# Four layers of attention with routed and shared experts over 2048 tokens

A Trainium2 kernel in raw Bass, and a series of changes to it. Each change is traced through the code, then its result is given.

The kernel is written as one instruction stream per engine, with named semaphores in `Z` ordering the streams and DMA semaphores such as `back` and `put` ordering the transfers. The 2048 tokens lie in `x` as 16 tiles of 128, taken in four groups, and `walk` places each engine's pieces (statistics, scaling, transposes, queries, attention tiles, routing) at numbered steps of a software pipeline. PE writes transposes, scores and products into eight PSUM banks, Scalar copies and applies activations, Vector does the maxima, subtractions, normalisation and table building, and Pool computes inverse roots and issues the indirect scatters. After each layer's walk the experts run over rows gathered from DRAM, and Vector's `combine` adds the weighted returned rows into `x`. The shared-expert parts of layers 0 and 2 start in the layer's own walk and, for layer 2, run on into the walk of layer 3.

## The inputs

The reference program's inputs, by name, type and shape:

~~~text
x: float32 [4, 512, 128]
ctx_1024: float32 [4, 32, 128]
mask_Bx1xSxS2_ik1: int32 [4, 1, 512, 32]
g_xattn: float32 [4]
g_ffn: float32 [4]
L0_xattn_Wq: float32 [128, 128]
L0_xattn_bq: float32 [128]
L0_xattn_Wk: float32 [128, 128]
L0_xattn_bk: float32 [128]
L0_xattn_Wv: float32 [128, 128]
L0_xattn_bv: float32 [128]
L0_xattn_Wo: float32 [128, 128]
L0_xattn_bo: float32 [128]
L0_ffn_ln_scale: float32 [128]
L0_ffn_ln_bias: float32 [128]
L0_ffn_gate_w: float32 [8, 128]
L0_ffn_Wg: float32 [8, 128, 256]
L0_ffn_Wu: float32 [8, 128, 256]
L0_ffn_Wd: float32 [8, 256, 128]
L0_ffn_sWg: float32 [128, 256]
L0_ffn_sWu: float32 [128, 256]
L0_ffn_sWd: float32 [256, 128]
L1_xattn_ln1_g: float32 [128]
L1_xattn_ln1_b: float32 [128]
L1_xattn_ln2_g: float32 [128]
L1_xattn_ln2_b: float32 [128]
L1_xattn_Wq: float32 [128, 128]
L1_xattn_Wk: float32 [128, 128]
L1_xattn_Wv: float32 [128, 128]
L1_xattn_Wfc: float32 [128, 128]
L1_ffn_router_w: float32 [128, 8]
L1_ffn_w1: float32 [8, 128, 512]
L1_ffn_w2: float32 [8, 512, 128]
L1_ffn_bias: float32 [1, 1, 128]
L2_xattn_Wv: float32 [8, 8]
L2_xattn_Wk: float32 [8, 8]
L2_xattn_Wq: float32 [8, 8]
L2_xattn_Wout: float32 [128, 128]
L2_xattn_bout: float32 [128]
L2_ffn_router_w: float32 [8, 128]
L2_ffn_expert_bias: float32 [8]
L2_ffn_w1: float32 [8, 256, 128]
L2_ffn_w3: float32 [8, 256, 128]
L2_ffn_w2: float32 [8, 128, 256]
L2_ffn_sw1: float32 [2, 256, 128]
L2_ffn_sw3: float32 [2, 256, 128]
L2_ffn_sw2: float32 [2, 128, 256]
L3_xattn_Wq: float32 [128, 128]
L3_xattn_bq: float32 [128]
L3_xattn_Wv: float32 [128, 128]
L3_xattn_bv: float32 [128]
L3_ffn_Wr: float32 [128, 8]
L3_ffn_W1: float32 [8, 128, 512]
L3_ffn_b1: float32 [8, 512]
L3_ffn_W2: float32 [8, 512, 128]
L3_ffn_b2: float32 [8, 128]
~~~

## The kernel

This version passes the check below. Parts that the changes do not touch are left out, as marked.

~~~python
import concourse.bass as bass
from concourse import mybir
from contextlib import ExitStack
F32 = mybir.dt.float32
BF16 = mybir.dt.bfloat16
I32 = mybir.dt.int32
U32 = mybir.dt.uint32
ALU = mybir.AluOpType
ACT = mybir.ActivationFunctionType
AX = mybir.AxisListType
P = 128
B, S, D, KEYS = 4, 512, 128, 32
TOK = B * S
NTILE = TOK // P
NG = B
GT = S // P
HEADS, HD = 16, 8
HC = P // KEYS
NC = HEADS // HC
VW = HC * HD + HC
E = 8
EPS = 1e-5
LAYERS = 4
TOPK = [2, 2, 2, 1]
WIDE = 512
FC = [2, 4, 2, 4]
CAP = TOK // E
SEG = 2 * E
REGION = TOK + P
ROW = P + 1
NOWHERE = 2 * TOK
TILES = [(k * TOK + E * (P - 1)) // P for k in TOPK]
TILES[1] = SEG * CAP // P
MAXT = max(TILES)
RING = 4
WARM_UP = 18
TURN = 2 * RING
HEAD = RING + 2
def flamingo(nc, x_d, ctx_d, mask_d, cols_d, rows_d, attnw_d, small_d, w1_d, w2_d, b1_d, b2_d, out_d):
    ctx = ExitStack()
    with ctx:
        def sb(name, shape, dt=F32):
            return ctx.enter_context(nc.sbuf_tensor(name, shape, dt))
        def sem(name):
            return ctx.enter_context(nc.semaphore(name))
# ... lines 46 to 142 left out
        region0 = sb("region0", [P, E])
        limit = sb("limit", [P, 2, E])
        row_base = [sb(f"row_base{i}", [P, 2, E], BF16) for i in range(2)]
        slot128 = sb("slot128", [P, NTILE])
        part = sb("part", [P, 1])
        upper = sb("upper", [P, E, E])
        seg_at = sb("seg_at", [P, TILES[1]])
        zeros = sb("zeros", [P, ROW])
        unused = sb("unused", [P, 1])
        bank = [ctx.enter_context(nc.psum_tensor(f"bank{i}", [P, 512], F32)) for i in range(8)]
        slots = nc.dram_tensor("slots", [E * REGION, ROW], F32, kind="Internal").ap()
        slots1 = nc.dram_tensor("slots1", [SEG * CAP, ROW], F32, kind="Internal").ap()
        result = nc.dram_tensor("result", [2 * TOK, D], F32, kind="Internal").ap()
        C = {n: cols[:, i:i + 1] for i, n in enumerate(
            ["bq0", "bk0", "ln1_g", "ln1_b", "ln2_g", "ln2_b", "ffn_g", "ffn_b", "bq3", "bv3"])}
        router = [cols[:, 10 + E * l:10 + E * (l + 1)] for l in range(LAYERS)]
        R = {n: i * P for i, n in enumerate(["bv0", "bo0", "bo2", "bv3", "ffn1"])}
        ebias = rows[:, 5 * P:5 * P + E]
        gates = rows[:, 5 * P + E:5 * P + E + 8]
        WQ = [attnw[:, 0, :], attnw[:, 4, :], blockw[:, 0, :], attnw[:, 9, :]]
        WK = [attnw[:, 1, :], attnw[:, 5, :], blockw[:, 1, :], attnw[:, 10, :]]
        WV = [attnw[:, 2, :], attnw[:, 6, :], blockw[:, 2, :], attnw[:, 10, :]]
        WO = [attnw[:, 3, :], attnw[:, 7, :], attnw[:, 8, :], None]
        SCALE = [HD ** -0.5, HD ** -0.5, D ** -0.5, 1.0]
# ... lines 167 to 171 left out
        ld_mask = sem("ld_mask")
        ld_heads = sem("ld_heads")
        ld_w = [sem(f"ld_w{l}") for l in range(LAYERS)]
        zero_done = sem("zero_done")
        const = sem("const")
        blk_done = sem("blk_done")
        tg_done = sem("tg_done")
        names = [
            "c_stat", "c_root", "c_norm", "c_t", "c_T", "c_k", "c_kT", "c_v", "c_blk",
            "a_stat", "a_root", "r_stat", "r_root", "r_again", "r_spread", "p_self",
            "a_sc", "a_xt", "a_xT", "a_q", "a_qT",
            "a_s", "a_sub", "a_exp", "a_pt", "a_pT", "a_pv", "a_o", "a_ot", "a_oT", "a_pr", "a_x",
            "x_done",
            "r_sc", "r_rows", "r_xt", "r_xT", "r_lg", "r_pick", "r_rank", "r_pos", "r_top",
            "r_ex",
            "m_pad", "m_diag", "m_row", "m_tab",
            "s_h", "s_gate", "s_act", "s_y", "s_x",
            "bo_rows", "t_x", "t_xT", "t_w", "t_h", "t_pre", "t_hid", "t_y", "t_ysb", "t_id", "t_go"]
        Z = {n: sem(n) for n in names}
        scat = [sem(f"scat{l}") for l in range(LAYERS)]
        padded = sem("padded")
        filled = [sem(f"filled{q}") for q in range(RING)]
        put = [sem(f"put{q}") for q in range(RING)]
        back = [sem(f"back{g}") for g in range(NG)]
        back_half = sem("back_half")
        out_done = sem("out_done")
        def grown(per_layer, l):
            return sum(per_layer[:l])
        PRE = [TILES[0], 0, TILES[2], 0]
        STAGED = [TILES[0], 0, TILES[2], TILES[3]]
        def tile_base(l, counts=TILES):
            return grown(counts, l)
        def ring_base(l, q, n=RING):
            return 16 * sum(len(range(q, TILES[i], n)) for i in range(l))
        def g_at(l, g):
            return l * NG + g
        def n_at(l, n):
            return l * NTILE + n
        PERIOD = [4, 4, 4, 3]
        AT = [dict(combine=-8, stats=-8, scale=-5, tokens=-3, context_T=-8, context=-7, queries=-2,
                   context_stat=1, context_root=2, context_norm=3, context_nT=5, stats_r=7, scale_r=7,
                   tokens_r=10, logits=10, pick=11, ranks=12, scatter=12,
                   place=13, next_context=18),
              dict(combine=-9, stats=-7.5, scale=-7, tokens=-4, queries=-3, stats_r=7,
                   scale_r=8, tokens_r=10, logits=10, pick=11, ranks=11, scatter=11, place=12, next_context=18),
              dict(combine=-9, stats=-7, scale=-6, tokens=-5, queries=-4, stats_r=7, scale_r=8, tokens_r=9,
                   logits=10, pick=11, ranks=12, scatter=12, place=13, next_context=20),
              dict(combine=-11.5, stats=-11.5, scale=-6, tokens=-5, queries=-5, stats_r=4, scale_r=5, tokens_r=7,
                   logits=8, pick=9, ranks=9, place=10, scatter=11)]
        BANK_R = [(1, 1, 1), (1, 1, 1), (1, 1, 1), (1, 3, 5)]
        GROUPS = range(NG)
        NSH = [1, 0, 2, 0]
        FIRST_PART = [20, 0, 24, 0]
        AHEAD = [4, 0, 2, 0]
        LATE_AT = [[], [], [-12] * 4 + [-11] * 3 + [-6] * 2 + [-5], []]
        def parts_of(l, groups):
            parts = []
            for g in groups:
                parts += [(g, i) for i in range(2 * NSH[l])]
# ... lines 231 to 233 left out
        def shared_parts(l):
            return parts_of(l, range(AHEAD[l])) if NSH[l] else []
        def late_parts(l):
            return parts_of(l, range(AHEAD[l], NG)) if NSH[l] and AHEAD[l] < NG else []
        def shared_slot(l, g):
            return 2 * (g % 2) if NSH[l] == 1 else 0
        def last_step(l):
            return int(max(AT[l]["place"], AT[l]["scatter"] + 3) + 0.5) + PERIOD[l] * (NG - 1)
        def walk(l, tile, pieces, part=None):
            for s in range(int(min(AT[l].values())) - 1, last_step(l) + 1):
                for now in (s - 0.5, s):
                    if now == s:
                        tile(l, s)
                    for distance, groups, piece in pieces:
                        g, rest = divmod(now - distance, PERIOD[l])
                        if rest == 0 and g in groups:
                            piece(l, int(g))
                if part is not None and l and NSH[l - 1]:
                    for at, (g, i) in zip(LATE_AT[l - 1], late_parts(l - 1)):
                        if at == s:
                            part(l - 1, g, i)
                if part is not None and FIRST_PART[l] <= s < FIRST_PART[l] + len(shared_parts(l)):
                    part(l, *shared_parts(l)[s - FIRST_PART[l]])
# ... lines 257 to 264 left out
        def numbers(engine, table, start, n, top):
            return nc.values_load_multi_w_load_instructions(
                table[0:1, bass.ds(start, n) if not isinstance(start, int) else slice(start, start + n)],
                engines=[engine], min_val=0, max_val=top,
                skip_runtime_bounds_check_because="the table's entries are clamped when it is made")[1]
# ... lines 270 to 278 left out
        def _(sp):
# ... lines 280 to 291 left out
            sp.dma_start(slots1.rearrange("(t p) d -> p t d", p=P),
                         zeros[:].unsqueeze(1).to_broadcast([P, SEG * CAP // P, ROW])).then_inc(zero_done, 16)
            for h in range(HEADS):
                sp.dma_start(small[h * HD:(h + 1) * HD], small_d).then_inc(ld_heads, 16)
# ... lines 296 to 317 left out
                def starts(first, n):
                    if l == 1:
                        return [(first + i) * P for i in range(n)]
                    return numbers(mybir.EngineType.SP, tab_r, first, n, E * REGION - P)
# ... lines 322 to 351 left out
        def _(pool):
# ... lines 353 to 393 left out
            selfs = [0]
            def own(instruction):
                selfs[0] += 1
                instruction.then_inc(Z["p_self"], 1)
                pool.wait_ge(Z["p_self"], selfs[0])
            def roots(lo, hi, done):
                own(pool.tensor_tensor(rstd[:, lo:hi], spread[:, lo:hi], minus_half[:, lo:hi], ALU.pow))
                pool.tensor_tensor(shift[:, lo:hi], away_from[:, lo:hi], rstd[:, lo:hi],
                                   ALU.mult).then_inc(done, 1)
            def root(l, g):
                pool.wait_ge(Z["a_stat"], g_at(l, g) + 1)
                if g_at(l, g):
                    pool.wait_ge(Z["a_sc"], g_at(l, g))
                roots(0, GT, Z["a_root"])
            def root_routed(l, g):
                pool.wait_ge(Z["r_stat"], g_at(l, g) + 1)
                if g_at(l, g):
                    pool.wait_ge(Z["r_sc"], g_at(l, g))
                roots(GT, 2 * GT, Z["r_root"])
                if l == 0:
                    pool.wait_ge(Z["r_spread"], g + 1)
                    if g:
                        pool.wait_ge(Z["r_pick"], g)
                    own(pool.tensor_tensor(rstd_twice[:], spread_twice[:], minus_half[:, 0:GT], ALU.pow))
                    own(pool.tensor_tensor(again[:], spread[:, GT:], rstd[:, GT:], ALU.mult))
                    pool.tensor_tensor(again[:], again[:], rstd_twice[:], ALU.mult).then_inc(Z["r_again"], 1)
            def scatter_rows(k, half):
                def scatter(l, g):
                    if k >= TOPK[l]:
                        return
                    pool.wait_ge(Z["r_pos"], g_at(l, g) + 1)
                    if k == 1:
                        pool.wait_ge(Z["r_rows"], g_at(l, g) + 1)
                    if l == 1 and g == 0 and k == half == 0:
                        pool.wait_ge(zero_done, 16)
                    for t in range(g * GT + half * GT // 2, g * GT + (half + 1) * GT // 2):
                        pool.indirect_dma_start(
                            out=(slots1 if l == 1 else slots)[:, :],
                            out_offset=bass.IndirectOffsetOnAxis(ap=pos[:, t, k:k + 1], axis=0),
                            in_=pay[:, k, t, :], in_offset=None,
                            bounds_check=(SEG * CAP if l == 1 else E * REGION) - 1, oob_is_err=False).then_inc(scat[l], 16)
                return scatter
            def context(l, g):
                pool.wait_ge(Z["c_stat"], 1)
                roots(GT, GT + 1, Z["c_root"])
            for l in range(LAYERS):
                at = AT[l]
                walk(l, lambda l, s: None, [
                    (at["stats"], GROUPS, root),
                    *([(at["context_root"], (0,), context)] if l == 0 else []),
                    (at["stats_r"], GROUPS, root_routed),
                    *[(at["scatter"] + 2 * k + half, GROUPS, scatter_rows(k, half))
                      for k in range(TOPK[l]) for half in range(2)]])
                base = tile_base(l)
                for s in range(TILES[l]):
                    pool.wait_ge(Z["t_ysb"], s + (base + 1))
                    pool.wait_ge(Z["t_id"], s + (base + 1))
                    pool.sem_inc(Z["t_go"], 1)
                    pool.indirect_dma_start(
                        out=result[:, :], out_offset=bass.IndirectOffsetOnAxis(ap=row[:, s % TURN:s % TURN + 1], axis=0),
                        in_=ysb[:, s % RING, :], in_offset=None,
                        bounds_check=2 * TOK - 1, oob_is_err=False).then_inc(put[s % RING], 16)
        @block.tensor
        def _(pe):
            pe.wait_ge(const, 2)
            def context(l, g=0):
                src = ctxTn if l == 1 else ctxT
                out = bank[5]
                if l == 0:
                    pe.wait_ge(Z["c_T"], 1)
                    pe.wait_ge(ld_small, 16 * 3)
                    pe.matmul(out[:, 3 * P:3 * P + E], C["ffn_b"].to_broadcast([P, P]), router[0], start=True, stop=True)
                if l == 1:
                    pe.wait_ge(ld_attn, 16)
                if l == 2:
                    pe.wait_ge(blk_done, 1)
                pe.matmul(out[:, 0:P], WK[l], src[:], start=True, stop=True).then_inc(Z["c_k"], 1)
                if l < 3:
                    for b in range(B):
                        keys = ctxR[:, 1 if l == 1 else 0, b].rearrange("p j k -> p (j k)")
                        last = pe.matmul(bank[6][:, b * P:(b + 1) * P], keys, WV[l], start=True, stop=l != 0)
                        if l == 0:
                            last = pe.matmul(bank[6][:, b * P:(b + 1) * P], ones[:],
                                             rows[0:1, R["bv0"]:R["bv0"] + P], start=False, stop=True)
                else:
                    for b in range(B):
                        pe.matmul(bank[6][0:KEYS, b * P:(b + 1) * P], src[:, b * KEYS:(b + 1) * KEYS], WV[l],
                                  start=True, stop=False)
                        last = pe.matmul(bank[6][0:KEYS, b * P:(b + 1) * P], ones[:, 0:KEYS],
                                         rows[0:1, R["bv3"]:R["bv3"] + P], start=False, stop=True)
                last.then_inc(Z["c_v"], 1)
            def context_T(l, g):
                pe.wait_ge(ld_ctx, 16)
                pe.transpose(bank[5][:, 0:P], ctx_sb[:], ident[:]).then_inc(Z["c_t"], 1)
            def context_nT(l, g):
                pe.wait_ge(Z["c_norm"], 1)
                pe.transpose(bank[1][:, 0:P], ctxn[:], ident[:]).then_inc(Z["c_t"], 1)
            def next_context(l, g):
                pe.wait_ge(Z["c_T"], 2)
                context(l + 1)
            def transpose_tokens(l, g):
                if l in (1, 2) and g == 0:
                    pe.wait_ge(back[0], 16 * sum(TOPK[:l]))
                    for i in range(WARM_UP):
                        pe.matmul(bank[0][:].rearrange("p (t n) -> p t n", t=GT), onesb[:],
# ... lines 499 to 502 left out
                last.then_inc(Z["a_xt"], 1)
            def queries(l, g):
                pe.wait_ge(Z["a_xT"], g_at(l, g) + 1)
                if l == g == 0:
                    pe.wait_ge(ld_small, 16 * 3)
                pe.matmul(bank[0][:], WQ[l], xT[:], start=True, stop=True).then_inc(Z["a_q"], 1)
            def tile(l, s):
# ... lines 510 to 530 left out
                if 0 <= s + 1 < NTILE:
                    n, N, g = s + 1, n_at(l, s + 1), (s + 1) // GT
                    pe.wait_ge(Z["a_qT"], g_at(l, g) + 1)
                    if N == 0:
                        pe.wait_ge(Z["c_blk"], 1)
                    if N >= 2:
                        pe.wait_ge(Z["a_sub"], N - 1)
                    if n == 0 and l == 1:
                        pe.wait_ge(Z["s_x"], NG)
                    out = bank[2 + n % 2][:]
                    last = pe.matmul(out, qT[:, g % 2, n % GT * P:(n % GT + 1) * P],
                                     kblk[:, g].rearrange("p h k -> p (h k)"), start=True, stop=l != 2)
                    if l == 2:
                        last = pe.matmul(out, maskT[:, n * P:(n + 1) * P], every[:].rearrange("k h i -> k (h i)"),
                                         start=False, stop=True)
                    last.then_inc(Z["a_s"], 1)
                if 0 <= s - 1 < NTILE:
                    n, N = s - 1, n_at(l, s - 1)
                    pe.wait_ge(Z["a_pT"], N + 1)
                    if N >= 1:
                        pe.wait_ge(Z["a_o"], N)
                    for c in range(NC):
                        last = pe.matmul(bank[6][:, c * VW:(c + 1) * VW], probT[:, n % 2, c, :], vblk[:, n // GT, c, :],
                                         start=True, stop=True)
# ... lines 555 to 561 left out
            def scores3(l, g):
                pe.wait_ge(Z["a_qT"], g_at(l, g) + 1)
                pe.wait_ge(Z["a_sub"], n_at(3, g))
                if g == 0:
                    pe.wait_ge(Z["s_x"], 2 * NG)
                for t in range(GT):
                    last = pe.matmul(bank[2][:, t * KEYS:(t + 1) * KEYS], qT[:, g % 2, t * P:(t + 1) * P],
# ... lines 569 to 604 left out
            def ranks(l, g):
# ... lines 606 to 608 left out
                out = bank[BANK_R[l][2]][:, 0:GT * SEG].rearrange("p (t k e) -> p t k e", t=GT, k=2)
                def add(out, w, counts, n, start=False, stop=False):
                    if l == 1:
                        return pe.matmul(out, w[:], counts.to_broadcast([P, n, 2, E]), start=start, stop=stop)
# ... lines 613 to 629 left out
            def spread_tables(l):
                if l == 1:
                    return
                n = TILES[l]
                pe.wait_ge(Z["m_diag"], max(1, l))
                pe.matmul(bank[BANK_R[l][2]][:, 0:3 * n].rearrange("p (i n) -> p i n", i=3), onesb[:],
                          diagonals[:, :, 0:n], start=True, stop=True).then_inc(Z["m_row"], 1)
            def shared(l, g, i):
                n = 2 * (NG * grown(NSH, l) + NSH[l] * g) + i
                if i < 2 * NSH[l]:
# ... lines 640 to 643 left out
                    if n >= 2:
                        pe.wait_ge(Z["s_act"], n - 1)
                    pe.matmul(bank[2 + c][:], w1[l][:, E + j, c * P:(c + 1) * P], xfT[:, g * S:(g + 1) * S],
                              start=True, stop=True)
                    pe.matmul(bank[4 + c][:], w1[l][:, E + j, (2 + c) * P:(3 + c) * P], xfT[:, g * S:(g + 1) * S],
                              start=True, stop=True).then_inc(Z["s_h"], 1)
                    return
                pe.wait_ge(Z["s_act"], n)
                pe.wait_ge(Z["a_x"], n_at(l, NTILE))
                m = (0 if l == 0 else NG) + g
                if m >= 2:
                    pe.wait_ge(Z["s_x"], m - 1)
                if g >= AHEAD[l]:
                    pe.wait_ge(Z["t_ysb"], tile_base(l + 1))
                h0 = shared_slot(l, g)
                for t in range(GT):
                    for c in range(i):
                        last = pe.matmul(bank[6 + g % 2][:, t * P:(t + 1) * P], hsh[:, h0 + c, t * P:(t + 1) * P],
                                         w2[l][:, E * 2 + c, :], start=c == 0, stop=c == i - 1)
                last.then_inc(Z["s_y"], 1)
            def experts(l):
                base = tile_base(l)
# ... lines 666 to 669 left out
                def transpose_x(k):
                    q = k % RING
                    pe.wait_ge(filled[q], 16 * (k // RING + 1) + ring_base(l, q))
                    pe.transpose(bank[k % 2][:, 0:P], xg[:, q, 0:D], ident[:]).then_inc(Z["t_x"], 1)
# ... lines 674 to 700 left out
                        second(k - 2, e[k - 2])
                steps(n, step, (mybir.EngineType.PE, l))
            for l in range(LAYERS):
                three = GROUPS if l == 3 else ()
                at = AT[l]
                walk(l, tile, [
                    *([(at["context_T"], (0,), context_T), (at["context"], (0,), context),
                       (at["context_nT"], (0,), context_nT)] if l == 0 else []),
                    (at["next_context"] if l < 3 else 0, (0,) if l < 3 else (), next_context),
                    (at["tokens"], GROUPS, transpose_tokens),
                    (at["queries"], GROUPS, queries),
                    (0, three, scores3), (2, three, transpose3), (3, three, values3),
                    (at["tokens_r"], GROUPS, transpose_routed),
                    (at["logits"], GROUPS, logits),
                    (at["ranks"], GROUPS, ranks)], shared)
                pe.wait_ge(ld_w[l], 16 * (4 if l == 3 else 2))
                rest_of_parts(l, shared, spread_tables)
                pe.wait_ge(Z["m_tab"], l + 1)
                experts(l)
        @block.scalar
        def _(act):
            act.wait_ge(const, 1)
            def preload(function):
                act.activation(unused[:], zeros[:, 0:1], function)
                act.drain()
            def context(l, g=0):
                src = bank[5]
                if l == 0:
                    act.wait_ge(ld_small, 16 * 3)
                    act.activation(tg[:], gates, ACT.Tanh).then_inc(tg_done, 1)
                act.wait_ge(Z["c_k"], l + 1)
                if l in (0, 3):
                    act.activation(kT[:], src[:, 0:P], ACT.Identity,
                                   bias=C["bk0" if l == 0 else "bv3"]).then_inc(Z["c_kT"], 1)
                else:
                    act.copy(kT[:], src[:, 0:P]).then_inc(Z["c_kT"], 1)
# ... lines 737 to 747 left out
            def context_nT(l, g):
                act.wait_ge(Z["c_t"], 2)
                act.activation(ctxTn[:], bank[1][:, 0:P], ACT.Identity, bias=C["ln1_b"], scale=C["ln1_g"])
                repeat_keys(1, ctxTn)
            def next_context(l, g):
                context(l + 1)
            def scale(dst, src, lo, done):
                for t in range(GT):
                    last = act.activation(dst(t), src(t), ACT.Identity, bias=shift[:, lo + t:lo + t + 1],
                                          scale=rstd[:, lo + t:lo + t + 1])
                last.then_inc(done, 1)
            def scale_tokens(l, g):
                act.wait_ge(Z["a_root"], g_at(l, g) + 1)
                if g_at(l, g):
                    act.wait_ge(Z["a_xt"], g_at(l, g))
                scale(lambda t: xn[:, t, :], lambda t: x[:, g * GT + t, :], 0, Z["a_sc"])
            def scale_routed(l, g):
                act.wait_ge(Z["r_root"], g_at(l, g) + 1)
                scale(lambda t: pay[:, 0, g * GT + t, 0:D], lambda t: x[:, g * GT + t, :], GT, Z["r_sc"])
            def copy_tokens(l, g):
                act.wait_ge(Z["a_xt"], g_at(l, g) + 1)
                if g_at(l, g):
                    act.wait_ge(Z["a_q"], g_at(l, g))
                if l == 1:
                    act.activation(xT[:], bank[0][:], ACT.Identity, bias=C["ln2_b"], scale=C["ln2_g"]).then_inc(Z["a_xT"], 1)
                else:
                    act.copy(xT[:], bank[0][:]).then_inc(Z["a_xT"], 1)
            def copy_queries(l, g):
                act.wait_ge(Z["a_q"], g_at(l, g) + 1)
                if l in (0, 3):
                    act.activation(qT[:, g % 2], bank[0][:], ACT.Identity,
                                   bias=C["bq0" if l == 0 else "bq3"]).then_inc(Z["a_qT"], 1)
                else:
                    act.copy(qT[:, g % 2], bank[0][:]).then_inc(Z["a_qT"], 1)
            def tile(l, s):
                if l == 3:
# ... lines 784 to 790 left out
                if 0 <= s < NTILE:
                    act.wait_ge(Z["a_sub"], n_at(l, s) + 1)
                    act.activation(prob[:, s % 2], prob[:, s % 2], ACT.Exp, scale=SCALE[l]).then_inc(Z["a_exp"], 1)
                if 0 <= s - 2 < NTILE:
                    n, N = s - 2, n_at(l, s - 2)
# ... lines 796 to 799 left out
            def exp3(l, g):
                act.wait_ge(Z["a_sub"], n_at(3, g) + 1)
                act.activation(prob[:, 0, 0:GT, :], prob[:, 0, 0:GT, :], ACT.Exp).then_inc(Z["a_exp"], 1)
            def copy3(l, g):
                act.wait_ge(Z["a_pt"], n_at(3, g) + 1)
                act.wait_ge(Z["a_pr"], n_at(3, g))
                act.copy(probT[0:KEYS, 0].rearrange("p t n -> p (t n)"), bank[4][0:KEYS, :]).then_inc(Z["a_pT"], 1)
            def copy_routed(l, g):
                act.wait_ge(Z["r_xt"], g_at(l, g) + 1)
                act.copy(xfT[:, g * S:(g + 1) * S], bank[1][:]).then_inc(Z["r_xT"], 1)
                if TOPK[l] == 2:
                    act.wait_ge(Z["r_sc"], g_at(l, g) + 1)
                    act.copy(pay[:, 1, g * GT:(g + 1) * GT, 0:D],
                             pay[:, 0, g * GT:(g + 1) * GT, 0:D]).then_inc(Z["r_rows"], 1)
            def exp_logits(l):
                act.wait_ge(Z["r_top"], l + 1)
                act.activation(ex[:], ex[:], ACT.Exp).then_inc(Z["r_ex"], 1)
            def shared(l, g, i):
                if i < 2 * NSH[l]:
                    n, c = 2 * (NG * grown(NSH, l) + NSH[l] * g) + i, i % 2
                    act.wait_ge(Z["s_h"], n + 1)
                    if n >= 2:
                        act.wait_ge(Z["s_act"], n - 1)
                    act.activation(gat[:, c, :], bank[2 + c][:], ACT.Silu).then_inc(Z["s_gate"], 1)
                elif l == 2 and (g, i) == late_parts(l)[-1]:
                    preload(ACT.Exp)
# ... lines 826 to 828 left out
                def copy_x(k):
                    act.wait_ge(Z["t_x"], k + (base + 1))
                    act.copy(xgT[:, k % 2, :], bank[k % 2][:, 0:P]).then_inc(Z["t_xT"], 1)
# ... lines 832 to 851 left out
                        function(k - 1, e.get(k - 1))
                steps(n, step, (mybir.EngineType.Activation, l) if l == 3 else None)
            for l in range(LAYERS):
                three = GROUPS if l == 3 else ()
                at = AT[l]
                walk(l, tile, [
                    *([(at["context_T"], (0,), context_T), (at["context"], (0,), context),
                       (at["context_nT"], (0,), context_nT)] if l == 0 else []),
                    (at["next_context"] if l < 3 else 0, (0,) if l < 3 else (), next_context),
                    (at["scale"], GROUPS, scale_tokens),
                    (at["tokens"], GROUPS, copy_tokens),
                    (at["queries"], GROUPS, copy_queries),
                    (0, three, exp3), (2, three, copy3),
                    (at["scale_r"], GROUPS, scale_routed),
                    (at["tokens_r"], GROUPS, copy_routed)], shared)
                exp_logits(l)
                if l in (1, 3):
                    preload(ACT.Gelu_apprx_tanh if l == 1 else ACT.Gelu)
                rest_of_parts(l, shared)
                if l == 3:
                    act.wait_ge(Z["m_tab"], l + 1)
# ... lines 873 to 877 left out
        def _(dve):
            dve.wait_ge(const, 2)
            def before_root(lo, hi, done, twice=False):
                dve.drain()
                dve.tensor_scalar(away_from[:, lo:hi], mv[:, lo:hi, 0], -1.0, None, ALU.mult)
# ... lines 883 to 886 left out
                last.then_inc(done, 1)
            def statistics(g, lo, done, twice=False):
                dve.drain()
                for t in range(GT):
                    dve.bn_stats(stat[:, lo + t, :], x[:, g * GT + t, :])
                dve.drain()
                for t in range(GT):
                    dve.bn_aggr(mv[:, lo + t, :], stat[:, lo + t, :])
                before_root(lo, lo + GT, done, twice)
            def stats(l, g):
                if g_at(l, g):
                    dve.wait_ge(Z["a_root"], g_at(l, g))
                if l == 0 and g < 2:
                    dve.wait_ge((ld_x, ld_more_x)[g], 16)
                statistics(g, 0, Z["a_stat"], l == 1)
            def stats_routed(l, g):
                if g_at(l, g):
                    dve.wait_ge(Z["r_root"], g_at(l, g))
                if l == 0 and g:
                    dve.wait_ge(Z["r_again"], g)
                elif l == 1 and g == 0:
                    dve.wait_ge(Z["r_again"], NG)
                statistics(g, GT, Z["r_stat"])
                if l == 0:
                    dve.tensor_scalar(spread_twice[:], mv[:, GT:, 1], 1 + EPS, EPS * EPS, ALU.mult,
                                      ALU.add).then_inc(Z["r_spread"], 1)
            def prepare(l, g):
                dve.wait_ge(ld_mask, 16)
# ... lines 915 to 943 left out
            def context_norm(l, g):
                dve.wait_ge(Z["c_root"], 1)
                dve.tensor_scalar(ctxn[:], ctx_sb[:], mv[:, GT, 0:1], rstd[:, GT:GT + 1], ALU.subtract,
                                  ALU.mult).then_inc(Z["c_norm"], 1)
            def more_bias(l, g):
                bias_rows(1, "bo2")
            def context(l, g=0):
                if l == 0:
                    dve.tensor_copy(vblk[:, :, :, HC * HD:VW].rearrange("p b c j -> p (b c) j"),
                                    chunkmask[:].unsqueeze(1).to_broadcast([P, B * NC, HC]))
                if l == 2:
                    dve.wait_ge(ld_heads, 16 * HEADS)
                    for i in range(3):
                        last = dve.tensor_tensor(blockw[:, i, :].rearrange("p (h e) -> p h e", h=HEADS),
                                                 small[:, i, :].unsqueeze(1).to_broadcast([P, HEADS, HD]),
                                                 headmask[:].unsqueeze(2).to_broadcast([P, HEADS, HD]), ALU.mult)
                    last.then_inc(blk_done, 1)
                if l < 3:
                    dve.wait_ge(Z["c_kT"], l + 1)
                    if l == 0:
                        dve.tensor_copy(router0_b[:], bank[5][:, 3 * P:3 * P + E])
                    for b in range(B):
                        dve.tensor_tensor(kblk[:, b],
                                          kT[:, b * KEYS:(b + 1) * KEYS].unsqueeze(1).to_broadcast([P, HEADS, KEYS]),
                                          headmask[:].unsqueeze(2).to_broadcast([P, HEADS, KEYS]), ALU.mult)
                    dve.wait_ge(Z["c_v"], l + 1)
                    for b in range(B):
                        last = dve.tensor_tensor(
                            vblk[:, b, :, 0:HC * HD].rearrange("p c (j d) -> p c j d", j=HC),
                            bank[6][:, b * P:(b + 1) * P].rearrange("p (c j d) -> p c j d", c=NC, j=HC),
                            chunkmask[:].unsqueeze(1).unsqueeze(3).to_broadcast([P, NC, HC, HD]), ALU.mult)
                    last.then_inc(Z["c_blk"], 1)
                else:
                    dve.wait_ge(Z["c_kT"], l + 1)
                    dve.wait_ge(Z["c_v"], l + 1)
                    dve.tensor_copy(v3[:].rearrange("p b d -> p (b d)"), bank[6][0:KEYS, :]).then_inc(Z["c_blk"], 1)
            def next_context(l, g):
                context(l + 1)
            def tile(l, s):
# ... lines 983 to 988 left out
                soft, norm = 0 <= s < NTILE, 0 <= s - 2 < NTILE
                if norm:
                    p, M = (s - 2) % 2, n_at(l, s - 2)
                    dve.wait_ge(Z["a_pv"], M + 1)
                    pv = bank[6][:, 0:NC * VW].rearrange("p (c w) -> p c w", c=NC)
                    dve.reciprocal(rinv[:, p, :].rearrange("p (c j) -> p c j", c=NC), pv[:, :, HC * HD:VW])
                if soft:
                    N = n_at(l, s)
                    dve.wait_ge(Z["a_s"], N + 1)
                    sc = bank[2 + s % 2][:].rearrange("p (h k) -> p h k", h=HEADS)
                    dve.tensor_reduce(mx[:, s % 2, :], sc, AX.X, ALU.max)
                if soft or norm:
                    dve.drain()
                if norm:
                    if M >= 2:
                        dve.wait_ge(Z["a_ot"], M - 1)
                    dve.tensor_tensor(o[:, p, :].rearrange("p (c j d) -> p c j d", c=NC, j=HC),
                                      pv[:, :, 0:HC * HD].rearrange("p c (j d) -> p c j d", j=HC),
                                      rinv[:, p, :].rearrange("p (c j) -> p c j", c=NC).unsqueeze(3)
                                      .to_broadcast([P, NC, HC, HD]), ALU.mult).then_inc(Z["a_o"], 1)
                if soft:
                    if N >= 2:
                        dve.wait_ge(Z["a_pt"], N - 1)
                    dve.tensor_tensor(prob[:, s % 2], sc, mx[:, s % 2, :].unsqueeze(2).to_broadcast([P, HEADS, KEYS]),
                                      ALU.subtract).then_inc(Z["a_sub"], 1)
            def soft3(l, g):
                dve.wait_ge(Z["a_s"], n_at(3, g) + 1)
                dve.wait_ge(Z["a_pt"], n_at(3, g))
                sc = bank[2][:, 0:GT * KEYS].rearrange("p (t k) -> p t k", t=GT)
                dve.tensor_reduce(mx[:, 0, 0:GT], sc, AX.X, ALU.max)
                dve.drain()
                dve.tensor_tensor(prob[:, 0, 0:GT, :], sc, mx[:, 0, 0:GT].unsqueeze(2).to_broadcast([P, GT, KEYS]),
                                  ALU.subtract).then_inc(Z["a_sub"], 1)
            def norm3(l, g):
                dve.wait_ge(Z["a_exp"], n_at(3, g) + 1)
# ... lines 1024 to 1030 left out
            def into_x3(l, g):
                dve.wait_ge(Z["a_pr"], n_at(3, g) + 1)
                xs = x[:, g * GT:(g + 1) * GT].rearrange("p t d -> p (t d)")
                dve.scalar_tensor_tensor(xs, bank[6][:], tg[:, 3:4], xs, ALU.mult, ALU.add).then_inc(Z["a_x"], 1)
            def pick(l, g):
                dve.wait_ge(Z["r_lg"], g_at(l, g) + 1)
                lg = bank[BANK_R[l][1]][:, 0:GT * E].rearrange("p (t e) -> p t e", t=GT)
                if l == 0:
                    dve.wait_ge(Z["r_again"], g + 1)
                    for t in range(GT):
                        dve.scalar_tensor_tensor(lgs[:, t], lg[:, t], again[:, t:t + 1], router0_b[:], ALU.mult, ALU.add)
# ... lines 1042 to 1055 left out
            def place_rows(l, g):
# ... lines 1057 to 1065 left out
                with nc.allow_low_precision(reason="counts up to 4, and whole numbers below 2 ** 24"):
                    dve.tensor_reduce(gsum[:, g].rearrange("p k e -> p (k e)"),
                                      picks[:, g].rearrange("p t k e -> p (k e) t"), AX.X, ALU.add)
                    dve.drain()
                    dve.tensor_reduce(pos[:, g * GT:(g + 1) * GT, :], place[:], AX.X, ALU.add).then_inc(Z["r_pos"], 1)
            def weights(l):
                dve.wait_ge(Z["r_ex"], l + 1)
# ... lines 1073 to 1086 left out
                    dve.tensor_scalar(sums[:], sums[:], EPS, None, ALU.add)
                    dve.drain()
                    dve.reciprocal(over[:], sums[:])
                    dve.drain()
                    dve.tensor_tensor(wts[:], wts[:], over[:].unsqueeze(2).to_broadcast([P, NTILE, 2]), ALU.mult)
                    dve.drain()
                if l == 1:
                    dve.tensor_tensor(wts[:], wts[:], kept[:], ALU.mult)
                    dve.drain()
                dve.tensor_scalar(wts[:], wts[:], tg[:, 4 + l:5 + l], None, ALU.mult)
            def tables(l):
                dve.tensor_tensor(ex[:], top[:], top[:, :, 0:1].to_broadcast([P, NTILE, 8]),
                                  ALU.subtract).then_inc(Z["r_top"], 1)
                if l == 1:
                    dve.tensor_copy(count[:], bank[1][:, GT * SEG:(GT + 1) * SEG])
                    dve.drain()
                    n = TILES[1]
                    dve.tensor_tensor(valid[:, 0:n].rearrange("p (e k j) -> p e k j", e=E, k=2),
                                      count[:].rearrange("p (k e) -> p e k", k=2).unsqueeze(3).to_broadcast([P, E, 2, CAP // P]),
# ... lines 1106 to 1150 left out
                dve.tensor_scalar(diagonals[:, 2, 0:n], ident[:, 0:n], fill[:], float(P), ALU.mult,
                                  ALU.min).then_inc(Z["m_diag"], 1)
                dve.wait_ge(Z["m_row"], max(1, l))
                spread = bank[BANK_R[l][2]][:, 0:3 * n].rearrange("p (i n) -> p i n", i=3)
                dve.tensor_copy(tab_e[:, 0:n], spread[0:1, 0])
# ... lines 1156 to 1160 left out
            def shared(l, g, i):
                m = (0 if l == 0 else NG) + g
                if i < 2 * NSH[l]:
                    n, c = 2 * (NG * grown(NSH, l) + NSH[l] * g) + i, i % 2
                    dve.wait_ge(Z["s_gate"], n + 1)
                    free = m - 1 if l == 0 else m
                    if free > 0:
                        dve.wait_ge(Z["s_y"], free)
                    dve.tensor_tensor(hsh[:, shared_slot(l, g) + i, :], gat[:, c, :], bank[4 + c][:], ALU.mult).then_inc(Z["s_act"], 1)
                    return
                dve.wait_ge(Z["s_y"], m + 1)
                xs = x[:, g * GT:(g + 1) * GT].rearrange("p t d -> p (t d)")
                dve.scalar_tensor_tensor(xs, bank[6 + g % 2][:], tg[:, 4 + l:5 + l], xs, ALU.mult,
                                         ALU.add).then_inc(Z["s_x"], 1)
            def experts(l):
                base = tile_base(l)
# ... lines 1177 to 1189 left out
                def gate_up(k):
                    p = k % 2
                    dve.wait_ge(Z["t_pre"], k + (pbase + 1))
                    dve.tensor_tensor(hid[:, p, 0:256], pre[:, p, 0:256], bank[2 + p][:, 256:512], ALU.mult).then_inc(Z["t_hid"], 1)
# ... lines 1194 to 1212 left out
                weights(l)
            def combine(l, g):
                parts = [(back_half, 0, GT // 2), (back[0], GT // 2, GT)] if g == 0 else [(back[g], g * GT, (g + 1) * GT)]
                for landed, t0, t1 in parts:
                    dve.wait_ge(landed, 16 * sum(TOPK[:l + 1]))
                    dve.drain()
                    for k in range(TOPK[l]):
# ... lines 1220 to 1227 left out
                if l == LAYERS - 1:
                    last.then_inc(Z["x_done"], 1)
            def combine_last(l, g):
                combine(l - 1, g)
            for l in range(LAYERS):
                three = GROUPS if l == 3 else ()
                at = AT[l]
                walk(l, tile, [
                    (0, three, soft3), (1, three, norm3), (4, three, into_x3),
                    (at["combine"], GROUPS if l else (), combine_last),
                    (at["stats"], GROUPS, stats),
                    *([(at["context"], (0,), context), (at["context_stat"], (0,), context_stat),
                       (at["context_norm"], (0,), context_norm), (4, (0,), prepare), (6, (0,), more_bias)] if l == 0 else []),
                    (at["next_context"] if l < 3 else 0, (0,) if l < 3 else (), next_context),
                    (at["stats_r"], GROUPS, stats_routed),
                    (at["pick"], GROUPS, pick),
                    (at["place"], GROUPS, place_rows)], shared)
                if l == 3:
                    dve.wait_ge(ld_w[3], 16 * 4)
                tables(l)
# ... lines 1248 to 1251 left out
def kernel(**inputs):
# ... lines 1253 to 1257 left out
    def columns(*names):
        return [a[n].reshape(P, 1) for n in names]
    def wide(*parts):
        return c(np.concatenate(parts, axis=2).transpose(1, 0, 2))
    def tall(w):
        e, f, d = w.shape
        return c(w.reshape(e, f // P, P, d).transpose(2, 0, 1, 3).reshape(P, e * (f // P), d))
    def stack(*ws):
        return np.concatenate([w if w.ndim == 3 else w[None] for w in ws], axis=0)
# ... lines 1267 to 1275 left out
    T = lambda w: w.transpose(0, 2, 1)
# ... lines 1277 to 1287 left out
    h = {n: nc.dram_tensor(f"in_{n}", v.shape, mybir.dt.from_np(v.dtype), kind="ExternalInput").ap()
         for n, v in arrays.items()}
    out = nc.dram_tensor("out_0", (TOK, D), F32, kind="ExternalOutput").ap()
# ... lines 1291 to 1295 left out
~~~

## The check

Each version is built for the chip and then run in the instruction-level simulator with its race detector on. The run must end, and the outputs must be finite and agree with the reference within bounds. A version can fail by a data race (a PSUM bank conflict among them), a semaphore race, a deadlock, NaN or inf, wrong values, a read of memory that it has not written, or a refusal by the build. The simulator fills memory that was never written with NaN and refuses most reads of bytes that still belong to an earlier tile.

## Change 1, to the kernel above

This one passes the check and is taken as given; a later change starts from it.

~~~diff
--- before.py
+++ after.py
@@ -1009,8 +1009,9 @@
                 if soft:
                     if N >= 2:
                         dve.wait_ge(Z["a_pt"], N - 1)
-                    dve.tensor_tensor(prob[:, s % 2], sc, mx[:, s % 2, :].unsqueeze(2).to_broadcast([P, HEADS, KEYS]),
-                                      ALU.subtract).then_inc(Z["a_sub"], 1)
+                    dve.tensor_tensor(prob[:, s % 2].rearrange("p (r h) k -> p r h k", r=2), sc,
+                                      mx[:, s % 2, :].rearrange("p (r h) -> p r h", r=2).unsqueeze(3)
+                                      .to_broadcast([P, 2, HEADS // 2, KEYS]), ALU.subtract).then_inc(Z["a_sub"], 1)
             def soft3(l, g):
                 dve.wait_ge(Z["a_s"], n_at(3, g) + 1)
                 dve.wait_ge(Z["a_pt"], n_at(3, g))
~~~

## Change 2, to the kernel above

This one passes the check and is taken as given; a later change starts from it.

~~~diff
--- before.py
+++ after.py
@@ -433,6 +433,19 @@
                             in_=pay[:, k, t, :], in_offset=None,
                             bounds_check=(SEG * CAP if l == 1 else E * REGION) - 1, oob_is_err=False).then_inc(scat[l], 16)
                 return scatter
+            def combine_last(l, g):
+                pool.wait_ge(back[g], 16 * sum(TOPK[:l]))
+                pool.wait_ge(Z["wts"], l)
+                ts = slice(g * GT, (g + 1) * GT)
+                xs = x[:, ts]
+                y = [pay[:, k, ts, 0:D] for k in range(2)]
+                for k in range(2):
+                    last = pool.tensor_tensor(y[k], y[k], wts[:, ts, k:k + 1].to_broadcast([P, GT, D]), ALU.mult)
+                own(last)
+                if l == 2:
+                    pool.tensor_tensor(xs, xs, brow[:].unsqueeze(1).to_broadcast([P, GT, D]), ALU.add)
+                own(pool.tensor_tensor(y[0], y[0], y[1], ALU.add))
+                pool.tensor_tensor(xs, xs, y[0], ALU.add).then_inc(Z["p_x"], 1)
             def context(l, g):
                 pool.wait_ge(Z["c_stat"], 1)
                 roots(GT, GT + 1, Z["c_root"])
~~~

## Change 3, on top of change 2

~~~diff
--- before.py
+++ after.py
@@ -178,14 +178,14 @@
         tg_done = sem("tg_done")
         names = [
             "c_stat", "c_root", "c_norm", "c_t", "c_T", "c_k", "c_kT", "c_v", "c_blk",
-            "a_stat", "a_root", "r_stat", "r_root", "r_again", "r_spread", "p_self",
+            "a_stat", "a_root", "r_stat", "r_root", "r_again", "r_spread", "p_self", "p_x",
             "a_sc", "a_xt", "a_xT", "a_q", "a_qT",
             "a_s", "a_sub", "a_exp", "a_pt", "a_pT", "a_pv", "a_o", "a_ot", "a_oT", "a_pr", "a_x",
             "x_done",
             "r_sc", "r_rows", "r_xt", "r_xT", "r_lg", "r_pick", "r_rank", "r_pos", "r_top",
             "r_ex",
             "m_pad", "m_diag", "m_row", "m_tab",
-            "s_h", "s_gate", "s_act", "s_y", "s_x",
+            "s_h", "s_gate", "s_act", "s_y", "s_x", "wts",
             "bo_rows", "t_x", "t_xT", "t_w", "t_h", "t_pre", "t_hid", "t_y", "t_ysb", "t_id", "t_go"]
         Z = {n: sem(n) for n in names}
         scat = [sem(f"scat{l}") for l in range(LAYERS)]
@@ -218,6 +218,7 @@
                    logits=10, pick=11, ranks=12, scatter=12, place=13, next_context=20),
               dict(combine=-11.5, stats=-11.5, scale=-6, tokens=-5, queries=-5, stats_r=4, scale_r=5, tokens_r=7,
                    logits=8, pick=9, ranks=9, place=10, scatter=11)]
+        LATER = [0, 1, 1, 1]
         BANK_R = [(1, 1, 1), (1, 1, 1), (1, 1, 1), (1, 3, 5)]
         GROUPS = range(NG)
         NSH = [1, 0, 2, 0]
@@ -452,7 +453,8 @@
             for l in range(LAYERS):
                 at = AT[l]
                 walk(l, lambda l, s: None, [
-                    (at["stats"], GROUPS, root),
+                    (at["combine"] + LATER[l], GROUPS[1:] if l else (), combine_last),
+                    (at["stats"], (0,), root), (at["stats"] + LATER[l], GROUPS[1:], root),
                     *([(at["context_root"], (0,), context)] if l == 0 else []),
                     (at["stats_r"], GROUPS, root_routed),
                     *[(at["scatter"] + 2 * k + half, GROUPS, scatter_rows(k, half))
@@ -720,8 +722,8 @@
                     *([(at["context_T"], (0,), context_T), (at["context"], (0,), context),
                        (at["context_nT"], (0,), context_nT)] if l == 0 else []),
                     (at["next_context"] if l < 3 else 0, (0,) if l < 3 else (), next_context),
-                    (at["tokens"], GROUPS, transpose_tokens),
-                    (at["queries"], GROUPS, queries),
+                    (at["tokens"], (0,), transpose_tokens), (at["tokens"] + LATER[l], GROUPS[1:], transpose_tokens),
+                    (at["queries"], (0,), queries), (at["queries"] + LATER[l], GROUPS[1:], queries),
                     (0, three, scores3), (2, three, transpose3), (3, three, values3),
                     (at["tokens_r"], GROUPS, transpose_routed),
                     (at["logits"], GROUPS, logits),
@@ -871,9 +873,9 @@
                     *([(at["context_T"], (0,), context_T), (at["context"], (0,), context),
                        (at["context_nT"], (0,), context_nT)] if l == 0 else []),
                     (at["next_context"] if l < 3 else 0, (0,) if l < 3 else (), next_context),
-                    (at["scale"], GROUPS, scale_tokens),
-                    (at["tokens"], GROUPS, copy_tokens),
-                    (at["queries"], GROUPS, copy_queries),
+                    (at["scale"], (0,), scale_tokens), (at["scale"] + LATER[l], GROUPS[1:], scale_tokens),
+                    (at["tokens"], (0,), copy_tokens), (at["tokens"] + LATER[l], GROUPS[1:], copy_tokens),
+                    (at["queries"], (0,), copy_queries), (at["queries"] + LATER[l], GROUPS[1:], copy_queries),
                     (0, three, exp3), (2, three, copy3),
                     (at["scale_r"], GROUPS, scale_routed),
                     (at["tokens_r"], GROUPS, copy_routed)], shared)
@@ -909,6 +911,8 @@
             def stats(l, g):
                 if g_at(l, g):
                     dve.wait_ge(Z["a_root"], g_at(l, g))
+                if l and g:
+                    dve.wait_ge(Z["p_x"], (l - 1) * (NG - 1) + g)
                 if l == 0 and g < 2:
                     dve.wait_ge((ld_x, ld_more_x)[g], 16)
                 statistics(g, 0, Z["a_stat"], l == 1)
@@ -1106,7 +1110,7 @@
                 if l == 1:
                     dve.tensor_tensor(wts[:], wts[:], kept[:], ALU.mult)
                     dve.drain()
-                dve.tensor_scalar(wts[:], wts[:], tg[:, 4 + l:5 + l], None, ALU.mult)
+                dve.tensor_scalar(wts[:], wts[:], tg[:, 4 + l:5 + l], None, ALU.mult).then_inc(Z["wts"], 1)
             def tables(l):
                 dve.tensor_tensor(ex[:], top[:], top[:, :, 0:1].to_broadcast([P, NTILE, 8]),
                                   ALU.subtract).then_inc(Z["r_top"], 1)
@@ -1247,8 +1251,8 @@
                 at = AT[l]
                 walk(l, tile, [
                     (0, three, soft3), (1, three, norm3), (4, three, into_x3),
-                    (at["combine"], GROUPS if l else (), combine_last),
-                    (at["stats"], GROUPS, stats),
+                    (at["combine"], (0,) if l else (), combine_last),
+                    (at["stats"], (0,), stats), (at["stats"] + LATER[l], GROUPS[1:], stats),
                     *([(at["context"], (0,), context), (at["context_stat"], (0,), context_stat),
                        (at["context_norm"], (0,), context_norm), (4, (0,), prepare), (6, (0,), more_bias)] if l == 0 else []),
                     (at["next_context"] if l < 3 else 0, (0,) if l < 3 else (), next_context),
~~~

The change moves the combine for groups after the first to Pool, adds semaphores `wts` and `p_x`, and shifts those groups' attention pieces by `LATER`. Two things are to be checked: whether Pool's read-modify-write of `x` in `combine_last` is ordered against every Vector write to the same groups, including `shared`, and whether the shifted pieces leave all engines an order free of circular waits.

Pool reaches `combine_last(l, g)` only after `root(l, 0)`, whose `a_stat` wait for 4l + 1 covers Vector's layer l - 1 work, drained in `statistics`. The parts of `LATE_AT[2]`, for groups 2 and 3, fall later, except the four at step -12. PE's part (3, 2) waits `s_act` for 21, so for Vector's (3, 0), which waits `s_y` for 7 from group 2's closing matmul; that close is thus among the seven parts up to step -11, and group 3's is over at -5. `stats(3, 1)` at -7.5 and `stats(3, 2)` at -4.5 follow them, and `root` waits for each before Pool combines groups 2 and 3. Vector's `stats(l, g)` in turn waits `p_x` for 3(l - 1) + g.

In layers 1 and 2 combine, stats, scale, tokens and queries ascend from 4g - 8 to at most 4g - 2, before `tile`'s `a_qT` wait at 4g - 1. In layer 3 combine and stats share 3g - 10.5; Pool lists `combine_last` before `root`, so `p_x` rises without that group's `a_stat`, and no circle closes.

Verdict: it passes the check.

Result: the version passed the check.

## Change 4, on top of change 1

~~~diff
--- before.py
+++ after.py
@@ -149,7 +149,13 @@
         seg_at = sb("seg_at", [P, TILES[1]])
         zeros = sb("zeros", [P, ROW])
         unused = sb("unused", [P, 1])
-        bank = [ctx.enter_context(nc.psum_tensor(f"bank{i}", [P, 512], F32)) for i in range(8)]
+        def banks(i, n=1):
+            return ctx.enter_context(nc.psum_tensor(f"bank{i}", [P, n * 512], F32))
+        bank = [banks(0), banks(1)]
+        pair = banks(2, 2)
+        bank += [pair[:, 0:512], pair[:, 512:1024]] + [banks(i) for i in range(4, 8)]
+        def scores(n):
+            return pair[:].rearrange("p (r o) -> p r o", r=2)[:, :, n % 2 * 256:(n % 2 + 1) * 256]
         slots = nc.dram_tensor("slots", [E * REGION, ROW], F32, kind="Internal").ap()
         slots1 = nc.dram_tensor("slots1", [SEG * CAP, ROW], F32, kind="Internal").ap()
         result = nc.dram_tensor("result", [2 * TOK, D], F32, kind="Internal").ap()
@@ -537,12 +543,16 @@
                         pe.wait_ge(Z["a_sub"], N - 1)
                     if n == 0 and l == 1:
                         pe.wait_ge(Z["s_x"], NG)
-                    out = bank[2 + n % 2][:]
-                    last = pe.matmul(out, qT[:, g % 2, n % GT * P:(n % GT + 1) * P],
-                                     kblk[:, g].rearrange("p h k -> p (h k)"), start=True, stop=l != 2)
+                    half = HEADS // 2
+                    for r in range(2):
+                        dims = slice(r * P // 2, (r + 1) * P // 2)
+                        last = pe.matmul(scores(n)[:, r], qT[dims, g % 2, n % GT * P:(n % GT + 1) * P],
+                                         kblk[dims, g, r * half:(r + 1) * half].rearrange("p h k -> p (h k)"),
+                                         start=True, stop=l != 2)
                     if l == 2:
-                        last = pe.matmul(out, maskT[:, n * P:(n + 1) * P], every[:].rearrange("k h i -> k (h i)"),
-                                         start=False, stop=True)
+                        for r in range(2):
+                            last = pe.matmul(scores(n)[:, r], maskT[:, n * P:(n + 1) * P],
+                                             every[:, 0:half].rearrange("k h i -> k (h i)"), start=False, stop=True)
                     last.then_inc(Z["a_s"], 1)
                 if 0 <= s - 1 < NTILE:
                     n, N = s - 1, n_at(l, s - 1)
@@ -995,8 +1005,8 @@
                 if soft:
                     N = n_at(l, s)
                     dve.wait_ge(Z["a_s"], N + 1)
-                    sc = bank[2 + s % 2][:].rearrange("p (h k) -> p h k", h=HEADS)
-                    dve.tensor_reduce(mx[:, s % 2, :], sc, AX.X, ALU.max)
+                    sc = scores(s).rearrange("p r (h k) -> p r h k", k=KEYS)
+                    dve.tensor_reduce(mx[:, s % 2, :].rearrange("p (r h) -> p r h", r=2), sc, AX.X, ALU.max)
                 if soft or norm:
                     dve.drain()
                 if norm:
~~~

The change puts banks 2 and 3 in one tensor `pair` and splits each score matmul into two 64-partition contractions, one per bank, with consecutive tiles alternating column halves. Two things are to be checked: whether PE may write one half of these banks while Vector reads the other, and whether `kblk` is zero for each head outside the partitions its contraction covers.

`scores(n)` takes 256 columns of each bank, from `n % 2 * 256`. Tile 0 uses columns 0-255 of banks 2 and 3, tile 1 columns 256-511 of the same banks, both on all 128 partitions. PE issues tile 0 at step -1 and raises `a_s` to 1. At step 0 it takes n = 1: the `a_qT` wait is the one tile 0 already passed, and `if N >= 2:` skips `a_sub`. Vector at step 0 waits `a_s` for 1, which covers tile 0's matmuls only, and its `dve.tensor_reduce` reads bank 2 while tile 1's first matmul may be writing there. The Trainium skill's PSUM page says that two engines on one bank and quadrant collide even at disjoint columns, with no arbitration. Later tiles are no better, since the `a_sub` wait for N - 1 covers only tile N - 2.

Contraction r covers partitions 64r to 64r + 63 and heads 8r to 8r + 7, the rows that `small[h * HD:(h + 1) * HD]` gives those heads with `HD` = 8. The unordered accesses to bank 2 decide, and the chip would suffer from them too.

Verdict: it fails with a data race.

Result: the version failed with a data race.

~~~text
PsumBankConflict: PSUM bank conflict (core 0): DVE READ(bank2) and the earlier PE WRITE(bank2) both use PSUM bank 2, partitions 0-31, and nothing orders them: the earlier instruction is PE instruction #19 and engine DVE is only synchronized with PE instructions through #18. Two engines may not access one 2048-byte PSUM bank within the same 32-partition quadrant at the same time, reads included and whether or not their bytes overlap (here partitions 0-127 on PE and 0-127 on DVE): the bank is one single-ported RAM per partition and the hardware does not arbitrate. On trn2 the NEFF runs to completion and NRT reports TRAINIUM_NC_ERROR_TYPE_PSUM_COLLISION (NRT_EXEC_COMPLETED_WITH_ERR, code 1004), a colliding read can return corrupted data and a colliding Activation or DVE write is mostly dropped; measured for every pairing of a PE write, an Activation read or write and a DVE read or write in one block, clean across quadrants and across banks. Order the two with a semaphore wait, or put them on different banks. (neuron-cc's scheduler fences such pairs, in a pass concourse does not run; Tile serializes the accesses to each PSUM bank.)
[cut]
~~~

## Change 5, on top of change 3

~~~diff
--- before.py
+++ after.py
@@ -873,9 +873,9 @@
                     *([(at["context_T"], (0,), context_T), (at["context"], (0,), context),
                        (at["context_nT"], (0,), context_nT)] if l == 0 else []),
                     (at["next_context"] if l < 3 else 0, (0,) if l < 3 else (), next_context),
-                    (at["scale"], (0,), scale_tokens), (at["scale"] + LATER[l], GROUPS[1:], scale_tokens),
-                    (at["tokens"], (0,), copy_tokens), (at["tokens"] + LATER[l], GROUPS[1:], copy_tokens),
-                    (at["queries"], (0,), copy_queries), (at["queries"] + LATER[l], GROUPS[1:], copy_queries),
+                    (at["scale"], GROUPS, scale_tokens),
+                    (at["tokens"], GROUPS, copy_tokens),
+                    (at["queries"], GROUPS, copy_queries),
                     (0, three, exp3), (2, three, copy3),
                     (at["scale_r"], GROUPS, scale_routed),
                     (at["tokens_r"], GROUPS, copy_routed)], shared)
@@ -911,8 +911,6 @@
             def stats(l, g):
                 if g_at(l, g):
                     dve.wait_ge(Z["a_root"], g_at(l, g))
-                if l and g:
-                    dve.wait_ge(Z["p_x"], (l - 1) * (NG - 1) + g)
                 if l == 0 and g < 2:
                     dve.wait_ge((ld_x, ld_more_x)[g], 16)
                 statistics(g, 0, Z["a_stat"], l == 1)
~~~

The change returns Scalar's `scale_tokens`, `copy_tokens` and `copy_queries` to unshifted steps and removes Vector's wait on `p_x` in `stats`. Two things are to be checked: whether Scalar's order stays free of circular waits with the shifted pieces on PE, Vector and Pool, and whether some remaining wait makes `stats` read each group of `x` only after Pool's `combine_last` has finished writing it.

Scalar's `scale_tokens(1, 1)` moves from step -2 to -3 and waits there for `a_root` at 6, which Pool gives in `root(1, 1)` at -2.5. That piece needs `a_stat` at 6 from `stats(1, 1)` and `a_sc` at 5 from `scale_tokens(1, 0)`, earlier in Scalar's stream. `stats(1, 1)` itself waits only for `a_root` at 5. This wait therefore closes no circle, and Scalar's moved pieces hold up neither `stats(1, 1)` nor Pool's combine of group 1.

Pool runs `root(1, 0)` at -7.5, `combine_last(1, 1)` at -4 and `root(1, 1)` at -2.5. The count of 5 in `a_root` is reached in `root(1, 0)`, before the combine begins, so it tells Vector nothing about it. In the other direction `combine_last(1, 1)` waits for `back[1]` at 32 and `wts` at 1, and `wts` rises in `weights(0)`, before Vector's layer 1. Pool's `a_stat` wait for 6 comes after its add. `p_x` is incremented with no waiter left. Vector's `dve.bn_stats` on `x` tiles 4 to 7 and Pool's add into those tiles are unordered, so the statistics can miss the routed rows.

Verdict: it fails with a data race.

Result: the version failed with a data race.

~~~text
RaceCondition: Single-core race (core 0)
WRITE(x) without proper synchronization with prior op READ(x) which is DVE instruction #497, but this WRITE is only synchronized with DVE instructions through #496.
Prior Instruction I-11564 : DVE BNStats out=[dt.float32@stat_set:[[48, 128], [1, 6]]] in=[dt.float32@x_set+512:[[2048, 128], [1, 128]]] 
Current Instruction I-1806 :  PL TensorTensor wait:S[p_self]>=20 out=[dt.float32@x_set+512:[[2048, 128], [1, 512]]] in=[dt.float32@x_set+512:[[2048, 128], [1, 512]], dt.float32@pay_set+516:[[4128, 128], [129, 4], [1, 128]]] op=AluOpType.add  update:S[p_x]++1
~~~
